# A change to a kernel

A Trainium2 kernel in raw Bass. Each change is traced through the code before it is run; then its result is given, and at the end why.

## The inputs

From the reference program:

~~~python
kernel_name = 'mk_dlrm_tower_d1_rec_r8_325c94'
~~~

The reference program's inputs, by name, type and shape:

~~~text
dense_ctx: float32 [2048, 16]
ids: int32 [2048, 40]
tbl_0: float32 [12500, 64]
tbl_1: float32 [1250, 64]
tbl_2: float32 [1250, 64]
tbl_3: float32 [125000, 64]
tbl_4: float32 [1250, 64]
tbl_5: float32 [12500, 64]
tbl_6: float32 [125000, 64]
tbl_7: float32 [1000, 64]
tbl_8: float32 [1000, 64]
tbl_9: float32 [125000, 64]
tbl_10: float32 [12500, 64]
tbl_11: float32 [1250, 64]
tbl_12: float32 [12500, 64]
tbl_13: float32 [1250, 64]
tbl_14: float32 [1000, 64]
tbl_15: float32 [1250, 64]
tbl_16: float32 [1250, 64]
tbl_17: float32 [1250, 64]
tbl_18: float32 [1250, 64]
tbl_19: float32 [1250, 64]
tbl_20: float32 [1000, 64]
tbl_21: float32 [1000, 64]
tbl_22: float32 [1250, 64]
tbl_23: float32 [1000, 64]
tbl_24: float32 [1250, 64]
tbl_25: float32 [12500, 64]
tbl_26: float32 [12500, 64]
tbl_27: float32 [1250, 64]
tbl_28: float32 [1250, 64]
tbl_29: float32 [12500, 64]
tbl_30: float32 [1250, 64]
tbl_31: float32 [1000, 64]
tbl_32: float32 [1000, 64]
tbl_33: float32 [1000, 64]
tbl_34: float32 [1000, 64]
tbl_35: float32 [1250, 64]
tbl_36: float32 [1250, 64]
tbl_37: float32 [1000, 64]
tbl_38: float32 [1000, 64]
tbl_39: float32 [1250, 64]
W_top1: float32 [796, 512]
b_top1: float32 [512]
W_top2: float32 [512, 256]
b_top2: float32 [256]
W_top3: float32 [256, 1]
L0_rec_W: float32 [780, 64, 64]
~~~

## The kernel

This version passes the check below.

~~~python
import concourse.bass as bass
import concourse.mybir as mybir
import numpy as np
from contextlib import ExitStack
B, F, D, DENSE = 2048, 40, 64, 16
N1, N2 = 512, 256
P128 = 128
SIZES = (512, 512, 512, 512)
GROUPS = len(SIZES)
GB = max(SIZES)
FIRST_ROW = [sum(SIZES[:_g]) for _g in range(GROUPS)]
TILES = [_s // P128 for _s in SIZES]
PAIRS = F // 2
JP = 4
J0 = PAIRS - JP
B_ROWS = 16
B_PAIRS = 2 * B_ROWS * 2 * JP
B_KEYS = B_ROWS + 1
REST_PAIRS, REST_COLS = 4 * (JP - 1), D
ORDER = list(range(F))
for _a, _b in ((31, 35), (23, 36), (21, 39)):
    ORDER[_a], ORDER[_b] = _b, _a
HOT_ROWS, HOT_TILES, HOT_CUT = 125, 8, 112
HOT_IDS, HOT_TABLES = J0, J0 + 2 * JP
def row_items(k):
    last = J0 if k < B_KEYS else PAIRS
    out = [("b", k)] if k < B_KEYS else []
    out += [("a", k, jp) for jp in range(last - 1, k, -1)]
    return out + ([("d", k)] if k % 4 == 0 else [])
A_US, DVE_US, ACT_US, HOT_US = 1.33, 1.15, 3.83, 42.0
RAMP_TO, A_LAST = 10, 8
def ramp_units(a_items, b_items):
    here = {k: max(HOT_US, 14.0 + 10.4 * (J0 - k)) for k in range(PAIRS)}
    out, a, i, now, act = [], 0, 0, HOT_US, HOT_US
    while a_items[a][1] >= RAMP_TO:
        a_here, b_here = here[a_items[a][1]], here[b_items[i][1]]
        if b_here <= now and act <= now + DVE_US:
            out.append((b_items[i], True))
            i, act, now = i + 1, max(act, now + DVE_US) + ACT_US, now + DVE_US
        elif a_here <= now:
            out.append((a_items[a], False))
            a, now = a + 1, now + A_US
        elif b_here <= now:
            out.append((b_items[i], False))
            i, now = i + 1, now + 2 * DVE_US
        else:
            now = min(a_here, b_here)
    a0, i0 = a, i
    apart = (len(a_items) - A_LAST - a0) / (len(b_items) - i0)
    while a < len(a_items) or i < len(b_items):
        if i < len(b_items) and a >= a0 + apart * (i - i0) and b_items[i][1] >= a_items[a][1]:
            out.append((b_items[i], i % 6 != 5))
            i += 1
        else:
            out.append((a_items[a], False))
            a += 1
    return out
def group_units(g):
    a_items = [item for k in reversed(range(PAIRS)) for item in row_items(k) if item[0] != "b"]
    b_items = [("b", k, t) for k in reversed(range(B_KEYS)) for t in range(TILES[g])]
    if g == 0:
        return [item for item, _ in ramp_units(a_items, b_items)]
    out, i = [], 0
    for a, item in enumerate(a_items):
        out.append(item)
        while i < len(b_items) and a >= 2 + 1.74 * i:
            out.append(b_items[i])
            i += 1
    return out
GROUP_UNITS = [group_units(_g) for _g in range(GROUPS)]
U0 = [sum(len(_u) for _u in GROUP_UNITS[:_g]) for _g in range(GROUPS + 1)]
UNITS = [(_g, _u) for _g in range(GROUPS) for _u in GROUP_UNITS[_g]]
TOTAL = len(UNITS)
A_AT = [_n for _n in range(TOTAL) if UNITS[_n][1][0] != "b"]
B_AT = [_n for _n in range(TOTAL) if UNITS[_n][1][0] == "b"]
A_INDEX = {_n: _a for _a, _n in enumerate(A_AT)}
B_INDEX = {_n: _b for _b, _n in enumerate(B_AT)}
A_ITEMS = [_u for _u in GROUP_UNITS[0] if _u[0] != "b"]
A_COUNT = len(A_ITEMS)
QUADS = (A_COUNT + 1) // 2
D_AT = [_n for _n in range(TOTAL) if UNITS[_n][1][0] == "d"]
PART = 32
PART_ENDS = (QUADS - PART, QUADS)
ZB_TILE = 2 * len(PART_ENDS)
ZT = ZB_TILE + 3
H2 = ZB_TILE - 2
RAMP_SUMS = [_act for _u, _act in ramp_units(A_ITEMS, [_u for _u in GROUP_UNITS[0] if _u[0] == "b"]) if _u[0] == "b"]
POOL_FROM = 110
B0 = [sum(B_KEYS * _t for _t in TILES[:_g]) for _g in range(GROUPS + 1)]
def z_part(q):
    part = sum(q >= end for end in PART_ENDS)
    return part, q - (PART_ENDS[part - 1] if part else 0)
def z_place(block, half):
    part, at = z_part(block // 4)
    return 32 * (block % 4) + at, 2 * part + half
def j_fields(k):
    return 2 * JP if k < B_ROWS else 2 * (JP - 1)
def z_column(k):
    return 4 * JP * (B_ROWS - 1 - k) if k < B_ROWS else B_PAIRS
def quad_units(q):
    g, x = divmod(q, QUADS)
    return [A_AT[g * A_COUNT + a] for a in range(2 * x, min(2 * x + 2, A_COUNT))]
def quads_before(a):
    if a < P_SLOTS:
        return 0
    g, x = divmod(a - P_SLOTS, A_COUNT)
    return g * QUADS + x // 2 + 1
def strip_ends(x, strip):
    if x == QUADS - 2 and A_COUNT % 2:
        return strip > 1
    return x + 1 in PART_ENDS
def unit_pairs(item):
    k = item[1]
    if item[0] == "d":
        return [(0, 1, 2 * k, 2 * k + 1, False, 0), (0, 0, 2 * k + 2, 2 * k + 3, True, 1),
                (1, 0, 2 * k + 4, 2 * k + 5, False, 0), (1, 1, 2 * k + 6, 2 * k + 7, True, 1)]
    return [(b, h, 2 * k + b, 2 * item[2] + h, False, b) for b in range(2) for h in range(2)]
def on_act(i):
    if i < len(RAMP_SUMS):
        return RAMP_SUMS[i]
    return UNITS[B_AT[i]][1][1] == B_ROWS or i % 6 != 5
def on_pool(i):
    return B_AT[i] >= POOL_FROM and not on_act(i)
def act_sums(i):
    return sum(on_act(x) for x in range(i))
def pool_sums(i):
    return sum(on_pool(x) for x in range(i))
def dve_sums(i):
    return i - act_sums(i) - pool_sums(i)
def v_slot(g, k):
    return 2 * J0 + k - J0 if k >= J0 else g % 2 * J0 + k
U_SLOTS, P_SLOTS, PB_SLOTS, STAGE_SLOTS = 3, 8, 3, 4
HOT_SLOTS = P_SLOTS
LAG = 3
HALF = GB // 2
MLP_STEPS = N1 // P128 + N2 // P128 + 1
W_COLS, WB_COLS = 2 * D, 2 * JP * D
CHUNK, W_SLOTS = 10 * W_COLS, 3
def w_layout(g):
    at, place = 0, {}
    for unit in GROUP_UNITS[g]:
        item = unit[:2] if unit[0] == "b" else unit
        if item in place:
            continue
        cols = D * j_fields(item[1]) if item[0] == "b" else W_COLS
        if at % CHUNK + cols > CHUNK:
            at += CHUNK - at % CHUNK
        place[item] = at
        at += cols
    return place, -(-at // CHUNK)
W_PLACES = [w_layout(_g) for _g in range(min(GROUPS, 2))]
W_LOADS = [W_PLACES[min(_g, 1)][1] for _g in range(GROUPS)]
CHUNKS = [(_g, _x) for _g in range(GROUPS) for _x in range(W_LOADS[_g])]
W_SETS = [0, W_LOADS[0], W_LOADS[0] + W_LOADS[1]]
def w_of(n):
    g, unit = UNITS[n]
    at = W_PLACES[min(g, 1)][0][unit[:2] if unit[0] == "b" else unit]
    return sum(W_LOADS[:g]) + at // CHUNK, at % CHUNK
W_LAST, W_FIRST = {}, {}
for _n in range(TOTAL):
    W_LAST[w_of(_n)[0]] = _n
    W_FIRST.setdefault(w_of(_n)[0], _n)
W_CUTS, W_APART, CONSTS_AT = 4, 2, W_SLOTS + 6
def cut_at(c, cut):
    if c < W_SLOTS:
        return 0
    first = W_LAST[c - W_SLOTS] + 1
    return min(first + W_APART * cut, W_FIRST[c] - 8) if cut else first
J_LAST = [max(_n for _n in range(TOTAL) if UNITS[_n][0] == _g and UNITS[_n][1][1] >= J0) for _g in range(GROUPS)]
def gathers(m):
    return 0 if m < JP else 2 * TILES[m // PAIRS]
def stage_index(m):
    g, r = divmod(m, PAIRS)
    return g * (PAIRS - JP) + r - JP
def ring_count(m):
    g, r = divmod(m, PAIRS)
    if r < JP:
        return sum(gathers(x * PAIRS + r) for x in range(g + 1))
    return sum(gathers(x) for x in range(m + 1)
               if x % PAIRS >= JP and (stage_index(m) - stage_index(x)) % STAGE_SLOTS == 0)
RUN_END, TIES_US, RAMP_UNITS = JP + 4, 40.0, 60
HOT_STEPS = [("tr", 0, 0)] + [s for _r in range(1, JP) for s in (("tr", 0, _r), ("back", 0, _r - 1))] + [("back", 0, JP - 1)]
MLP_APART = 10
def red_at(q):
    late = 1 if q % QUADS == PART_ENDS[0] else 0
    return min(quad_units(q)[-1] + LAG + 0.1 + late, TOTAL - 0.4 + 0.0001 * q)
def ztr_at(g, x):
    return B_AT[B0[g + 1] - 1] + 7.2 - 8 * x
def mlp_at(g, m):
    at = red_at((g + 1) * QUADS - 1)
    return at + 0.01 * (m + 1) if g == GROUPS - 1 else int(at) + 8.6 + MLP_APART * m
def pair_needed(step):
    return step[1] * PAIRS + PAIRS - 1 - UNITS[step[2]][1][1]
def mix_at(n):
    g, (_, k) = UNITS[n]
    free = quads_before(A_INDEX[n])
    return max(n - 4, TR_UNIT[g * PAIRS + PAIRS - 1 - k] + 0.31, red_at(free - 1) + 0.01 if free else 0)
def tr_before(m):
    before = stage_index(m) - STAGE_SLOTS
    if m % PAIRS < JP or before < 0:
        return 0
    return before // (PAIRS - JP) * PAIRS + before % (PAIRS - JP) + JP + 1
def stage_free(m, transposed):
    return transposed >= tr_before(m) and (m % PAIRS or m < 2 * PAIRS or transposed >= 0)
SUM_US = 3.0
STEP_US = {"main": 0.885, "red": 0.885, "tr": 0.65, "ztr": 1.0}
GATHER_US, PAUSE_US, REST_US, LAND_US = 1.25, 0.2, 0.6, 6.0
SPACE_US = (1.5, 1.6, 1.7, 1.8)
def step_us(step):
    if step[0] == "mlp":
        return 6.15 if step[2] < 4 else 3.6 if step[2] < 6 else 0.7
    return STEP_US[step[0]]
def schedule():
    steps = [(n, ("main", UNITS[n][0], n)) for n in range(TOTAL)]
    steps += [(red_at(q), ("red", *divmod(q, QUADS))) for q in range(GROUPS * QUADS)]
    steps += [(ztr_at(g, x), ("ztr", g, x)) for g in range(GROUPS) for x in range(2)]
    steps += [(mlp_at(g, m), ("mlp", g, m)) for g in range(GROUPS) for m in range(MLP_STEPS)]
    steps = [s for _, s in sorted(steps, key=lambda x: x[0])]
    landed, end = {}, 5.0
    for m in range(RUN_END):
        end += gathers(m) * GATHER_US
        landed[m] = end + 2.2
    owed, sums = [], []
    out, marks, count, now, due, pair = list(HOT_STEPS), [], {"main": 0, "red": 0, "mlp": 0, "ztr": 0}, HOT_US, TIES_US, JP
    issued, pool = RUN_END, end
    for at, step in enumerate(steps):
        if step[0] == "main":
            need = pair_needed(step)
            while pair <= need:
                while pair not in landed:
                    marks.append(None)
                    due = max(due, now) + GATHER_US + REST_US
                    pool = max(pool + GATHER_US, due)
                    if len(marks) == sum(gathers(m) for m in range(RUN_END, issued + 1)):
                        landed[issued] = pool + LAND_US
                        issued += 1
                now = max(now, landed[pair]) + STEP_US["tr"] + (1.3 if pair == need else 0)
                out.append(("tr", *divmod(pair, PAIRS)))
                pair += 1
        if pair < issued and landed[pair] <= now and (pair < 2 * PAIRS or count["main"] >= U0[pair // PAIRS - 1] + 4):
            out.append(("tr", *divmod(pair, PAIRS)))
            now += STEP_US["tr"]
            pair += 1
        out.append(step)
        now += step_us(step)
        count[step[0]] += 1
        if step[0] == "main" and UNITS[step[2]][1][0] == "b" and on_pool(B_INDEX[step[2]]):
            owed.append((now + 2.0, B_INDEX[step[2]]))
        while owed and owed[0][0] <= now:
            sums.append((owed.pop(0)[1], len(marks)))
            pool = max(pool, now) + SUM_US
        room = int(step_us(steps[at + 1]) / 1.9) if at + 1 < len(steps) else 0
        room = max(room, 1 + int((now - due) / SPACE_US[0]) if count["main"] < RAMP_UNITS else 0)
        if due > now + (0.9 if room > 1 else 0):
            continue
        for extra in range(max(room, 1)):
            if issued == GROUPS * PAIRS or step[0] == "ztr" or not stage_free(issued, pair):
                break
            marks.append(None if extra else (step[0], count[step[0]]))
            if count["main"] < RAMP_UNITS:
                pool, due = max(pool + GATHER_US + PAUSE_US, now), due + SPACE_US[0]
            else:
                pool = max(pool + GATHER_US, now + 1.9 * extra)
                if extra + 1 >= room:
                    due = max(now + 1.9 * extra - 1.0, due) + SPACE_US[issued // PAIRS]
            if len(marks) == sum(gathers(m) for m in range(RUN_END, issued + 1)):
                landed[issued] = pool + LAND_US
                issued += 1
    sums += [(i, len(marks)) for _, i in owed]
    return out, marks, sums
PE_STEPS, GATHER_MARKS, POOL_SUMS = schedule()
TR_UNIT, _units = [], 0
for _s in PE_STEPS:
    if _s[0] == "main":
        _units += 1
    elif _s[0] == "tr":
        TR_UNIT.append(_units - 0.5 + 0.0001 * len(TR_UNIT))
U_USES = [s for s in PE_STEPS if s[0] != "red"]
U_AT = {s: k for k, s in enumerate(U_USES)}
def act_order():
    steps = [(TR_UNIT[m] + 0.3, ("v", 0, m)) for m in range(PAIRS)]
    steps += [(TR_UNIT[min(r + 1, JP - 1)] + 0.30005 + 0.00001 * r, ("vn", 0, r)) for r in range(JP)]
    steps += [(red_at(g * QUADS + end - 1) + 0.00001, ("z", g, p)) for g in range(GROUPS)
              for p, end in enumerate(PART_ENDS)]
    steps += [(B_AT[i] + 1.5 + 0.2 * j, ("sum", i, j)) for i in range(len(B_AT)) if on_act(i)
              for j in range(2 * j_fields(UNITS[B_AT[i]][1][1]))]
    steps += [(ztr_at(g, x) + 0.00001, ("zb", g, x)) for g in range(GROUPS) for x in range(2)]
    steps += [(mlp_at(g, m) + 0.00001, ("mlp", g, m)) for g in range(GROUPS) for m in range(MLP_STEPS)]
    return [s for _, s in sorted(steps, key=lambda x: x[0])]
ACT_STEPS = act_order()
Z_STEPS = [s for s in ACT_STEPS if s[0] in ("z", "zb")]
Z_COUNT = {s: n + 1 for n, s in enumerate(Z_STEPS)}
def z_tiles(step):
    if step[0] == "z":
        return (2 * step[2], 2 * step[2] + 1)
    return () if step[2] else (ZB_TILE, ZB_TILE + 1)
def build(nc, ids, ids_hot, tables, dense, w_units, w1, b1, w2, b2, w3, y):
    fp32, i32 = mybir.dt.float32, mybir.dt.int32
    ALU = mybir.AluOpType
    ACT = mybir.ActivationFunctionType
    AX = mybir.AxisListType
    ctx = ExitStack()
    with ctx:
        def sb(name, shape, dt=fp32):
            return ctx.enter_context(nc.sbuf_tensor(name, shape, dt))
        def sem(name):
            return ctx.enter_context(nc.semaphore(name))
        V = sb("V", [P128, 2 * J0 + JP, GB])
        VN = sb("VN", [P128, 2, GB // P128, WB_COLS])
        wf = sb("wf", [P128, W_SLOTS, CHUNK])
        P = sb("P", [P128, P_SLOTS, 2, GB])
        PB = sb("PB", [P128, PB_SLOTS, 2, WB_COLS])
        zB = sb("zB", [P128, GB // P128, B_PAIRS + REST_COLS])
        z = sb("z", [P128, ZT, GB])
        w1s = sb("w1s", [P128, ZT, N1])
        w2s = sb("w2s", [P128, N1 // P128, N2])
        w3s = sb("w3s", [P128, N2 // P128])
        b1s = sb("b1s", [P128, N1 // P128])
        b2s = sb("b2s", [P128, N2 // P128])
        h1 = sb("h1", [P128, N1 // P128, GB])
        stage = sb("stage", [P128, STAGE_SLOTS, GB // P128, P128])
        idx = sb("idx", [P128, B // P128, F], i32)
        ident = sb("ident", [P128, P128])
        sel = sb("sel", [P128, 63])
        ranks = sb("ranks", [P128, HOT_TILES])
        rest = sb("rest", [P128, 512])
        Ups = ctx.enter_context(nc.psum_tensor("Ups", [P128, U_SLOTS, 2, 512], fp32))
        Zps = ctx.enter_context(nc.psum_tensor("Zps", [P128, 2, 512], fp32))
        idx_loaded = sem("idx_loaded")
        idx_rest = sem("idx_rest")
        rested = sem("rested")
        consts_loaded = sem("consts_loaded")
        ranks_made = sem("ranks_made")
        ids_loaded = [sem(f"ids_loaded{n}") for n in range(2)]
        ids_zeroed = sem("ids_zeroed")
        ids_spread = sem("ids_spread")
        hot_loaded = [sem(f"hot_loaded{n}") for n in range(JP)]
        hot_made = sem("hot_made")
        hot_read = sem("hot_read")
        back_done = sem("back_done")
        vn_done = sem("vn_done")
        ident_zeroed = sem("ident_zeroed")
        ident_ready = sem("ident_ready")
        sel_zeroed = sem("sel_zeroed")
        sel_ready = sem("sel_ready")
        gathered = [sem(f"gathered{n}") for n in range(STAGE_SLOTS)]
        natural = [sem(f"natural{n}") for n in range(JP)]
        wf_loaded = [sem(f"wf_loaded{n}") for n in range(W_SLOTS)]
        dense_loaded = sem("dense_loaded")
        tr_done = sem("tr_done")
        main_done = sem("main_done")
        red_done = sem("red_done")
        ztr_done = sem("ztr_done")
        mlp_done = sem("mlp_done")
        mul_done = sem("mul_done")
        sums_act = sem("sums_act")
        sums_dve = sem("sums_dve")
        sums_pool = sem("sums_pool")
        halved = sem("halved")
        rest_zeroed = sem("rest_zeroed")
        v_done = sem("v_done")
        v_copied = sem("v_copied")
        mixed = [sem(f"mixed{n}") for n in range(2)]
        z_done = sem("z_done")
        mlp_out = sem("mlp_out")
        y_written = sem("y_written")
        block = ctx.enter_context(nc.Block())
        def wait(eng, s, value):
            if value > 0:
                eng.wait_ge(s, value)
        def natural_rows(m, t):
            g, r = divmod(m, PAIRS)
            if r < JP:
                at = P128 * (JP - 1 - r)
                return VN[:, g % 2, t, at:at + P128]
            return stage[:, stage_index(m) % STAGE_SLOTS, t, :]
        def wait_v(eng, m):
            if m < PAIRS:
                eng.wait_ge(v_done, m + 1)
            else:
                eng.wait_ge(v_copied, m - PAIRS + 1)
        def landed(m):
            r = m % PAIRS
            return natural[r] if r < JP else gathered[stage_index(m) % STAGE_SLOTS]
        def hot(n):
            return P[:HOT_ROWS, n % HOT_SLOTS, :, :]
        def hot_table(eng, r, f):
            j = 2 * (JP - 1 - r) + f
            table = tables[ORDER[2 * J0 + j]].rearrange("(p k) e -> p (k e)", k=HOT_TILES)
            for rows in (slice(0, HOT_CUT), slice(HOT_CUT, HOT_ROWS)):
                eng.dma_start(V[rows, HOT_TABLES + j, :], table[rows, :]).then_inc(hot_loaded[r], 16)
        @block.sync
        def _(sp):
            sp.dma_start(idx[:, :TILES[0], :], ids[:, :TILES[0], :]).then_inc(idx_loaded, 16)
            for r in range(JP):
                j = 2 * (JP - 1 - r)
                if r < 2:
                    ends = (j, j + 2) if r == 0 else (0, j + 2)
                    sp.wait_ge(ids_zeroed, r + 1)
                    sp.dma_start(V[0:P128:32, HOT_IDS + ends[0]:HOT_IDS + ends[1], :].bitcast(i32),
                                 ids_hot[ends[0]:ends[1], :].partition_broadcast(4)).then_inc(ids_loaded[r], 16)
                hot_table(sp, r, 1)
            sp.dma_start(idx[:, TILES[0]:, :], ids[:, TILES[0]:, :]).then_inc(idx_rest, 16)
            mixes = 0
            def mix(n):
                g, (_, k) = UNITS[n]
                a, rows = A_INDEX[n], SIZES[g]
                wait_v(sp, g * PAIRS + PAIRS - 1 - k)
                wait(sp, red_done, quads_before(a))
                lo, hi = slice(0, D), slice(D, 2 * D)
                for to, b, source, at in ((hi, 0, hi, k), (lo, 0, lo, k + 1), (lo, 1, hi, k + 2), (hi, 1, lo, k + 3)):
                    sp.dma_start(P[to, a % P_SLOTS, b, :rows], V[source, v_slot(g, at), :rows]
                                 ).then_inc(mixed[D_AT.index(n) % 2], 16)
            for c, (group, load) in enumerate(CHUNKS):
                while mixes < len(D_AT) and mix_at(D_AT[mixes]) < cut_at(c, 0):
                    mix(D_AT[mixes])
                    mixes += 1
                if c >= W_SLOTS:
                    sp.wait_ge(main_done, cut_at(c, 0))
                if c == CONSTS_AT:
                    for dst, src in (
                        (w1s[:, :, :], w1),
                        (w2s[:, :, :], w2.rearrange("(k p) n -> p k n", p=P128)),
                        (w3s[:, :], w3),
                        (b1s[:, :], b1),
                        (b2s[:, :], b2),
                    ):
                        sp.dma_start(dst, src).then_inc(consts_loaded, 16)
                for g in range(GROUPS):
                    if c == w_of(J_LAST[g])[0] + 4:
                        t0, at = FIRST_ROW[g] // P128, B_PAIRS + REST_PAIRS
                        wait(sp, ztr_done, 2 * g)
                        sp.wait_ge(rest_zeroed, 1)
                        sp.dma_start(zB[:, :TILES[g], at:at + DENSE], dense[:, t0:t0 + TILES[g], :]
                                     ).then_inc(dense_loaded, 16)
                x = W_SETS[min(group, 1)] + load
                for cut in range(W_CUTS):
                    at = cut * CHUNK // W_CUTS
                    while mixes < len(D_AT) and mix_at(D_AT[mixes]) < cut_at(c, cut):
                        mix(D_AT[mixes])
                        mixes += 1
                    if c >= W_SLOTS and cut:
                        sp.wait_ge(main_done, cut_at(c, cut))
                    sp.dma_start(wf[:, c % W_SLOTS, at:at + CHUNK // W_CUTS],
                                 w_units[:, x * CHUNK + at:x * CHUNK + at + CHUNK // W_CUTS]
                                 ).then_inc(wf_loaded[c % W_SLOTS], 16)
            for n in D_AT[mixes:]:
                mix(n)
            sp.wait_ge(y_written, 16 * GROUPS)
        @block.gpsimd
        def _(pool):
            pool.memset(ident[:, :], 0.0).then_inc(ident_zeroed, 1)
            pool.wait_ge(ident_zeroed, 1)
            pool.affine_select(out=ident[:, :], in_=ident[:, :], compare_op=ALU.not_equal, fill=1.0, base=0,
                               pattern=[[-1, P128]], channel_multiplier=1).then_inc(ident_ready, 1)
            pool.iota(ranks[:, :], pattern=[[1, HOT_TILES]], base=0, channel_multiplier=HOT_TILES,
                      allow_small_or_imprecise_dtypes=True).then_inc(ranks_made, 1)
            pool.wait_ge(idx_loaded, 16)
            pool.wait_ge(ident_ready, 1)
            marks, rests, issued, summed = iter(GATHER_MARKS), 0, 0, 0
            def row_sums(i):
                n = B_AT[i]
                g, (_, k, t) = UNITS[n]
                at = z_column(k)
                pool.wait_ge(mul_done, n + 1)
                wait(pool, ztr_done, 2 * g)
                p = PB[:, i % PB_SLOTS, :, :].rearrange("p b (j e) -> p (b j) e", e=D)
                adds = 5 * pool_sums(i)
                for s in range(6):
                    e = D >> s + 1
                    if s:
                        pool.wait_ge(halved, adds + s)
                    if s < 5:
                        pool.tensor_tensor(p[:, :, :e], p[:, :, :e], p[:, :, e:2 * e], ALU.add).then_inc(halved, 1)
                pool.tensor_tensor(zB[:, t, at:at + 4 * JP], p[:, :, 0], p[:, :, 1], ALU.add).then_inc(sums_pool, 1)
            for m in range(JP, GROUPS * PAIRS):
                g, r = divmod(m, PAIRS)
                if m == PAIRS:
                    pool.wait_ge(idx_rest, 16)
                if r == 0 and g > 1:
                    pool.wait_ge(mul_done, U0[g - 1])
                wait(pool, tr_done, tr_before(m))
                for t in range(TILES[g]):
                    for f in range(2):
                        while m >= RUN_END and summed < len(POOL_SUMS) and POOL_SUMS[summed][1] <= issued:
                            row_sums(POOL_SUMS[summed][0])
                            summed += 1
                        issued += m >= RUN_END
                        mark = next(marks) if m >= RUN_END else None
                        if mark:
                            kind, count = mark
                            pool.wait_ge({"main": main_done, "red": red_done, "mlp": mlp_done}[kind], count)
                        elif m >= RUN_END:
                            rests += 1
                            pool.memset(rest[:, :] if m >= PAIRS else rest[:, :P128], 0.0).then_inc(rested, 1)
                            pool.wait_ge(rested, rests)
                        field = ORDER[2 * (PAIRS - 1 - r) + f]
                        pool.indirect_dma_start(
                            out=natural_rows(m, t)[:, D * f:D * f + D], out_offset=None, in_=tables[field][:, :],
                            in_offset=bass.IndirectOffsetOnAxis(
                                ap=idx[:, FIRST_ROW[g] // P128 + t, field:field + 1], axis=0),
                        ).then_inc(landed(m), 16)
            for i, _ in POOL_SUMS[summed:]:
                row_sums(i)
        @block.scalar
        def _(act):
            for r in range(JP):
                hot_table(act, r, 0)
            for step in ACT_STEPS:
                kind, g, x = step
                if kind == "sum":
                    n = B_AT[g]
                    (group, (_, k, t)) = UNITS[n]
                    b, j = divmod(x, j_fields(k))
                    at = z_column(k) + x
                    if x == 0:
                        act.wait_ge(mul_done, n + 1)
                        wait(act, ztr_done, 2 * group)
                    p = PB[:, g % PB_SLOTS, b, D * j:D * j + D]
                    last = act.activation(p, p, ACT.Copy, accum_out=zB[:, t, at:at + 1])
                    if x == 2 * j_fields(k) - 1:
                        last.then_inc(sums_act, 1)
                    continue
                rows = SIZES[g]
                if kind == "v":
                    slot = U_AT[("tr", g, x)] % U_SLOTS
                    act.wait_ge(tr_done, x + 1)
                    act.copy(V[:, v_slot(g, PAIRS - 1 - x), :rows], Ups[:, slot, 0, :rows]).then_inc(v_done, 1)
                elif kind == "vn":
                    slot = U_AT[("back", 0, x)] % U_SLOTS
                    at = P128 * (JP - 1 - x)
                    act.wait_ge(back_done, x + 1)
                    act.copy(VN[:, 0, :, at:at + P128],
                             Ups[:, slot, 0, :].rearrange("p (t e) -> p t e", e=P128)).then_inc(vn_done, 1)
                elif kind == "z":
                    act.wait_ge(red_done, g * QUADS + PART_ENDS[x])
                    if g:
                        act.wait_ge(mlp_done, (g - 1) * MLP_STEPS + 4)
                    if g and 2 * x == H2:
                        act.wait_ge(y_written, 16 * g)
                    act.copy(z[:, 2 * x:2 * x + 2, :rows], Zps[:, :, :rows]).then_inc(z_done, 1)
                elif kind == "zb":
                    slot = U_AT[("ztr", g, x)] % U_SLOTS
                    act.wait_ge(ztr_done, 2 * g + 2 - x)
                    if g:
                        act.wait_ge(mlp_done, (g - 1) * MLP_STEPS + 4)
                    if x:
                        act.copy(z[:, ZT - 1, :HALF], Ups[:, slot, 0, :HALF]).then_inc(z_done, 1)
                    else:
                        act.copy(z[:, ZB_TILE:ZB_TILE + 2, :rows], Ups[:, slot, :, :rows]).then_inc(z_done, 1)
                else:
                    slot = U_AT[("mlp", g, x)] % U_SLOTS
                    out, halves = Ups[:, slot, 0, :rows], Ups[:, slot, :, :HALF]
                    if g == 0 and x == 0:
                        act.wait_ge(consts_loaded, 16 * 5)
                    act.wait_ge(mlp_done, g * MLP_STEPS + x + 1)
                    if x < 4:
                        act.activation(h1[:, x, :].rearrange("p (b n) -> p b n", n=HALF), halves, ACT.Relu,
                                       bias=b1s[:, x:x + 1]).then_inc(mlp_out, 1)
                    elif x < 6:
                        act.activation(z[:, H2 + x - 4, :rows], out, ACT.Relu, bias=b2s[:, x - 4:x - 3]
                                       ).then_inc(mlp_out, 1)
                    else:
                        act.copy(z[:, H2, :P128], out[:, :P128]).then_inc(mlp_out, 1)
                        act.wait_ge(mlp_out, (g + 1) * MLP_STEPS)
                        act.dma_start(y[FIRST_ROW[g]:FIRST_ROW[g] + rows, :].rearrange("(t n) o -> t (n o)", n=P128),
                                      z[0:P128:32, H2, :P128]).then_inc(y_written, 16)
        @block.vector
        def _(dve):
            first = HOT_TABLES - 2
            dve.memset(V[:, first:HOT_TABLES, :], 0.0).then_inc(ids_zeroed, 1)
            dve.memset(V[:, HOT_IDS:first, :], 0.0).then_inc(ids_zeroed, 1)
            dve.memset(zB[:, :, B_PAIRS:], 0.0).then_inc(rest_zeroed, 1)
            dve.memset(sel[:, :], 0.0).then_inc(sel_zeroed, 1)
            dve.wait_ge(sel_zeroed, 1)
            dve.memset(sel[:, 31:32], 1.0).then_inc(sel_ready, 1)
            dve.wait_ge(ranks_made, 1)
            for r in range(JP):
                j = HOT_IDS + 2 * (JP - 1 - r)
                if r < 2:
                    dve.wait_ge(ids_loaded[r], 16)
                spread = V[:, j:j + 2, :].bitcast(i32)
                dve.stream_shuffle(spread, spread, [0] * 32).then_inc(ids_spread, 1)
                dve.wait_ge(ids_spread, r + 1)
                dve.wait_ge(hot_loaded[r], 16 * 4)
                for x in range(HOT_TILES):
                    n = HOT_TILES * r + x
                    before, last = divmod(n - HOT_SLOTS, HOT_TILES)
                    if n >= HOT_SLOTS and last == HOT_TILES - 1:
                        dve.wait_ge(tr_done, before + 1)
                    elif n >= HOT_SLOTS:
                        dve.wait_ge(hot_read, (HOT_TILES - 1) * before + last + 1)
                    dve.tensor_scalar(hot(n), V[:HOT_ROWS, j:j + 2, :].bitcast(i32), ranks[:HOT_ROWS, x:x + 1], None,
                                      ALU.is_equal).then_inc(hot_made, 1)
            def row_sums(n):
                g, (_, k, t) = UNITS[n]
                i = B_INDEX[n]
                at = z_column(k)
                dve.wait_ge(mul_done, n + 1)
                wait(dve, ztr_done, 2 * g)
                fields = j_fields(k)
                dve.tensor_reduce(zB[:, t, at:at + 2 * fields].rearrange("p (b j) -> p b j", b=2),
                                  PB[:, i % PB_SLOTS, :, :D * fields].rearrange("p b (j e) -> p b j e", e=D), AX.X, ALU.add
                                  ).then_inc(sums_dve, 1)
            owed, copied = None, PAIRS
            for n in range(TOTAL):
                while copied < GROUPS * PAIRS and TR_UNIT[copied] < n:
                    g, r = divmod(copied, PAIRS)
                    slot = U_AT[("tr", g, r)] % U_SLOTS
                    dve.wait_ge(tr_done, copied + 1)
                    if r < JP:
                        dve.wait_ge(mul_done, J_LAST[g - 1] + 1)
                    elif g > 1:
                        dve.wait_ge(mul_done, U0[g - 1])
                    dve.tensor_copy(V[:, v_slot(g, PAIRS - 1 - r), :SIZES[g]], Ups[:, slot, 0, :SIZES[g]]
                                    ).then_inc(v_copied, 1)
                    copied += 1
                g, unit = UNITS[n]
                rows, slot, k = SIZES[g], U_AT[("main", g, n)] % U_SLOTS, unit[1]
                dve.wait_ge(main_done, n + 1)
                if unit[0] == "b":
                    i = B_INDEX[n] - PB_SLOTS
                    if i >= 0 and on_act(i):
                        dve.wait_ge(sums_act, act_sums(i + 1))
                    elif i >= 0 and on_pool(i):
                        dve.wait_ge(sums_pool, pool_sums(i + 1))
                    elif i >= 0:
                        dve.wait_ge(sums_dve, dve_sums(i + 1))
                    if B_INDEX[n] == 0:
                        dve.wait_ge(vn_done, JP)
                    cols = D * j_fields(k)
                    v = VN[:, g % 2, unit[2]:unit[2] + 1, WB_COLS - cols:].to_broadcast([P128, 2, cols])
                    dve.tensor_tensor(PB[:, B_INDEX[n] % PB_SLOTS, :, :cols], Ups[:, slot, :, :cols], v, ALU.mult
                                      ).then_inc(mul_done, 1)
                else:
                    p = P[:, A_INDEX[n] % P_SLOTS, :, :rows]
                    if unit[0] == "d":
                        v = p
                        mix, turn = D_AT.index(n) % 2, D_AT.index(n) // 2
                        dve.wait_ge(mixed[mix], 16 * 4 * (turn + 1))
                    else:
                        jp = v_slot(g, unit[2])
                        v = V[:, jp:jp + 1, :rows].to_broadcast([P128, 2, rows])
                        wait(dve, red_done, quads_before(A_INDEX[n]))
                    dve.tensor_tensor(p, Ups[:, slot, :, :rows], v, ALU.mult).then_inc(mul_done, 1)
                if owed is not None:
                    row_sums(owed)
                owed = None
                if unit[0] == "b" and not on_act(B_INDEX[n]) and not on_pool(B_INDEX[n]):
                    owed = n
        @block.tensor
        def _(pe):
            pe.wait_ge(ident_ready, 1)
            pe.wait_ge(sel_ready, 1)
            def wait_slot(step):
                at = U_AT[step] - U_SLOTS
                if at < 0:
                    return
                kind, g, x = U_USES[at]
                if kind == "main":
                    pe.wait_ge(mul_done, x + 1)
                elif kind == "tr":
                    wait_v(pe, g * PAIRS + x)
                elif kind == "back":
                    pe.wait_ge(vn_done, x + 1)
                elif kind == "ztr":
                    pe.wait_ge(z_done, Z_COUNT[("zb", g, x)])
                else:
                    pe.wait_ge(mlp_out, g * MLP_STEPS + x + 1)
            for step in PE_STEPS:
                kind, g, x = step
                size = SIZES[g]
                if kind != "red":
                    wait_slot(step)
                    slot = U_AT[step] % U_SLOTS
                if kind == "tr" and (g, x) < (0, JP):
                    j = HOT_TABLES + 2 * (JP - 1 - x)
                    pe.wait_ge(hot_loaded[x], 16 * 4)
                    for c in range(HOT_TILES):
                        n = HOT_TILES * x + c
                        pe.wait_ge(hot_made, n + 1)
                        for f in range(2):
                            last = pe.matmul(Ups[D * f:D * f + D, slot, 0, :], V[:HOT_ROWS, j + f, D * c:D * c + D],
                                             hot(n)[:, f, :], start=c == 0, stop=c == HOT_TILES - 1)
                        if c < HOT_TILES - 1:
                            last.then_inc(hot_read, 1)
                    last.then_inc(tr_done, 1)
                elif kind == "back":
                    pe.wait_ge(v_done, x + 1)
                    for t in range(TILES[0]):
                        last = pe.transpose(Ups[:, slot, 0, P128 * t:P128 * (t + 1)],
                                            V[:, v_slot(0, PAIRS - 1 - x), P128 * t:P128 * (t + 1)], ident[:, :])
                    last.then_inc(back_done, 1)
                elif kind == "tr":
                    m = g * PAIRS + x
                    pe.wait_ge(landed(m), 16 * ring_count(m))
                    for t in range(TILES[g]):
                        last = pe.transpose(Ups[:, slot, 0, P128 * t:P128 * (t + 1)], natural_rows(m, t), ident[:, :])
                    last.then_inc(tr_done, 1)
                elif kind == "main":
                    unit = UNITS[x][1]
                    k = unit[1]
                    c, at = w_of(x)
                    pe.wait_ge(wf_loaded[c % W_SLOTS], 16 * W_CUTS * (c // W_SLOTS + 1))
                    wait_v(pe, g * PAIRS + PAIRS - 1 - k)
                    for strip in range(4):
                        out = slice(32 * strip, 32 * strip + 32)
                        for b in range(2):
                            rows = slice(D * b, D * b + D)
                            if unit[0] == "b":
                                r0 = P128 * unit[2] + 32 * strip
                                cols = D * j_fields(k)
                                last = pe.matmul(Ups[out, slot, b, :cols], V[rows, v_slot(g, k), r0:r0 + 32],
                                                 wf[rows, c % W_SLOTS, at:at + cols], start=True, stop=True)
                            else:
                                bank, pair = b, k
                                if unit[0] == "d":
                                    bank = int(b == strip // 2)
                                    pair = k + 2 * bank + b
                                last = pe.matmul(Ups[out, slot, bank, :size],
                                                 wf[rows, c % W_SLOTS, at + 32 * strip:at + 32 * strip + 32],
                                                 V[rows, v_slot(g, pair), :size], start=True, stop=True)
                    last.then_inc(main_done, 1)
                elif kind == "red":
                    part, at = z_part(x)
                    units = quad_units(g * QUADS + x)
                    pe.wait_ge(mul_done, units[-1] + 1)
                    if at == 0:
                        copied = ("z", g, part - 1) if part else ("z", g - 1, len(PART_ENDS) - 1)
                        wait(pe, z_done, Z_COUNT.get(copied, 0))
                    for strip in range(2 * len(units)):
                        a = A_INDEX[units[strip // 2]]
                        out = slice(32 * strip, 32 * strip + 32)
                        for h in range(2):
                            rows = slice(D * h, D * h + D)
                            last = pe.matmul(Zps[out, h, :size], sel[rows, 31 - at:63 - at],
                                             P[rows, a % P_SLOTS, strip % 2, :size],
                                             start=at == 0, stop=strip_ends(x, strip))
                    last.then_inc(red_done, 1)
                elif kind == "ztr":
                    end = B0[g] + TILES[g] if x else B0[g + 1]
                    pe.wait_ge(sums_act, act_sums(end))
                    wait(pe, sums_dve, dve_sums(end))
                    wait(pe, sums_pool, pool_sums(end))
                    if x:
                        pe.wait_ge(dense_loaded, 16 * (g + 1))
                        for t in range(TILES[g]):
                            out, cols = slice(D * (t // 2), D * (t // 2) + D), slice(P128 * (t % 2), P128 * (t % 2) + P128)
                            last = pe.matmul(Ups[out, slot, 0, cols], zB[:, t, B_PAIRS:], ident[:, :], start=True, stop=True)
                    else:
                        for h in range(2):
                            for t in range(TILES[g]):
                                last = pe.transpose(Ups[:, slot, h, P128 * t:P128 * (t + 1)],
                                                    zB[:, t, P128 * h:P128 * (h + 1)], ident[:, :])
                    last.then_inc(ztr_done, 1)
                elif x < 4:
                    if x == 0:
                        pe.wait_ge(consts_loaded, 16 * 5)
                    cols = slice(P128 * x, P128 * (x + 1))
                    tiles = [(s, k) for s in Z_STEPS if s[1] == g for k in z_tiles(s)]
                    for n, (s, k) in enumerate(tiles):
                        if x == 0:
                            pe.wait_ge(z_done, Z_COUNT[s])
                        for b in range(2):
                            pe.matmul(Ups[:, slot, b, :HALF], w1s[:, k, cols], z[:, k, HALF * b:HALF * b + HALF],
                                      start=n == 0, stop=False)
                    if x == 0:
                        pe.wait_ge(z_done, Z_COUNT[("zb", g, 1)])
                    for b in range(2):
                        rows = slice(D * b, D * b + D)
                        last = pe.matmul(Ups[:, slot, b, :HALF], w1s[rows, ZT - 1, cols], z[rows, ZT - 1, :HALF],
                                         start=False, stop=True)
                    last.then_inc(mlp_done, 1)
                elif x < 6:
                    for k in range(4):
                        if x == 4:
                            pe.wait_ge(mlp_out, g * MLP_STEPS + k + 1)
                        last = pe.matmul(Ups[:, slot, 0, :size], w2s[:, k, P128 * (x - 4):P128 * (x - 3)],
                                         h1[:, k, :size], start=k == 0, stop=k == 3)
                    last.then_inc(mlp_done, 1)
                else:
                    for k in range(2):
                        pe.wait_ge(mlp_out, g * MLP_STEPS + 5 + k)
                        for t in range(TILES[g]):
                            last = pe.matmul(Ups[32 * t:32 * t + 1, slot, 0, :P128], w3s[:, k:k + 1],
                                             z[:, H2 + k, P128 * t:P128 * (t + 1)], start=k == 0, stop=k == 1)
                    last.then_inc(mlp_done, 1)
def kernel(**inputs):
    import concourse.bacc as bacc
    from concourse.bass_utils import run_bass_kernel_spmd
    W = np.asarray(inputs["L0_rec_W"])
    W1 = np.asarray(inputs["W_top1"])
    first = {}
    for i in range(F):
        first[i] = sum(F - 1 - a for a in range(i)) - i - 1
    def pair(a, b):
        i, j = min(ORDER[a], ORDER[b]), max(ORDER[a], ORDER[b])
        return first[i] + j, ORDER[a] > ORDER[b]
    wu = np.zeros((2, D, W_SETS[-1] * CHUNK), W.dtype)
    w1 = np.zeros((P128, ZT, N1), W1.dtype)
    for g, (places, _) in enumerate(W_PLACES):
        for item, at in places.items():
            at += W_SETS[g] * CHUNK
            if item[0] == "b":
                for b in range(2):
                    for j in range(j_fields(item[1])):
                        n, swapped = pair(2 * item[1] + b, F - j_fields(item[1]) + j)
                        wu[b, :, at + D * j:at + D * j + D] = W[n].T if swapped else W[n]
            else:
                for _, half, i, j, turned, rows in unit_pairs(item):
                    n, swapped = pair(i, j)
                    wu[rows, :, at + D * half:at + D * half + D] = W[n].T if turned != swapped else W[n]
    for n, item in enumerate(A_ITEMS):
        for block, half, i, j, _, _ in unit_pairs(item):
            row, tile = z_place(2 * n + block, half)
            w1[row, tile] = W1[pair(i, j)[0]]
    for k in range(B_KEYS):
        for b in range(2):
            for j in range(j_fields(k)):
                at = z_column(k) + j_fields(k) * b + j
                w1[at % P128, ZB_TILE + at // P128] = W1[pair(2 * k + b, F - j_fields(k) + j)[0]]
    pairs = F * (F - 1) // 2
    w1[REST_PAIRS:REST_PAIRS + DENSE, ZT - 1] = W1[pairs:]
    w1[REST_COLS:, ZT - 1] = w1[:REST_COLS, ZT - 1]
    arrays = {
        "ids_hot": np.ascontiguousarray(np.asarray(inputs["ids"])[:GB, ORDER[2 * J0:]].T),
        "ids": np.ascontiguousarray(np.asarray(inputs["ids"]).reshape(B // P128, P128, F).transpose(1, 0, 2)),
        "dense": np.ascontiguousarray(
            np.asarray(inputs["dense_ctx"]).reshape(B // P128, P128, DENSE).transpose(1, 0, 2)),
        "w_units": wu.reshape(P128, W_SETS[-1] * CHUNK),
        "w1": w1,
        "b1": np.ascontiguousarray(np.asarray(inputs["b_top1"]).reshape(-1, P128).T),
        "w2": np.ascontiguousarray(inputs["W_top2"]),
        "b2": np.ascontiguousarray(np.asarray(inputs["b_top2"]).reshape(-1, P128).T),
        "w3": np.ascontiguousarray(np.asarray(inputs["W_top3"]).reshape(-1, P128).T),
    }
    for f in range(F):
        arrays[f"tbl_{f}"] = np.ascontiguousarray(inputs[f"tbl_{f}"])
    nc = bacc.Bacc("TRN2", target_bir_lowering=False, num_devices=1)
    t = {k: nc.dram_tensor(k, a.shape, mybir.dt.from_np(a.dtype), kind="ExternalInput").ap()
         for k, a in arrays.items()}
    y = nc.dram_tensor("y", [B, 1], mybir.dt.float32, kind="ExternalOutput").ap()
    build(nc, t["ids"], t["ids_hot"], [t[f"tbl_{f}"] for f in range(F)], t["dense"], t["w_units"], t["w1"], t["b1"],
          t["w2"], t["b2"], t["w3"], y)
    r = run_bass_kernel_spmd(nc, [arrays], core_ids=[0])
    return r.results[0]["y"]
~~~

## The check

Each version is built for the chip and then run in the instruction-level simulator with its race detector on. The run must end, and the outputs must be finite and agree with the reference within bounds. A version can fail by a data race, a semaphore race, a deadlock, NaN or inf, wrong values, a read of memory that it has not written, or a refusal by the build. The simulator fills memory that was never written with NaN and refuses most reads of bytes that still belong to an earlier tile. The race detector takes semaphore waits and drains, with what follows from them, as order. Queue order serves between TensorE's matmuls and transposes, except in the row-tile case below; on another engine it does not order a compute instruction's write after an earlier compute instruction's read, whatever the distance. It also counts as data races, when nothing orders them, two engines on one PSUM bank and 32-partition quadrant, reads included; two matmuls from different row tiles of one tiling mode into one bank and quadrant; and two Pool instructions in which different Q7 cores both read or both write the same 16 partitions, the cores being counted from each operand's start partition. A wait on an engine's compute instruction covers its earlier compute instructions. Most reads of SBUF or PSUM bytes last written under another tensor's name are refused, padding included.

## Change 1, to the kernel above

~~~diff
--- before.py
+++ after.py
@@ -21,7 +21,8 @@
 for _a, _b in ((31, 35), (23, 36), (21, 39)):
     ORDER[_a], ORDER[_b] = _b, _a
 HOT_ROWS, HOT_TILES, HOT_CUT = 125, 8, 112
-HOT_IDS, HOT_TABLES = J0, J0 + 2 * JP
+V_RING = 20
+HOT_IDS, HOT_TABLES = V_RING - 2 * JP, V_RING - 4 * JP
 def row_items(k):
     last = J0 if k < B_KEYS else PAIRS
     out = [("b", k)] if k < B_KEYS else []
@@ -128,7 +129,7 @@
 def dve_sums(i):
     return i - act_sums(i) - pool_sums(i)
 def v_slot(g, k):
-    return 2 * J0 + k - J0 if k >= J0 else g % 2 * J0 + k
+    return V_RING + k - J0 if k >= J0 else (J0 * g + J0 - 1 - k) % V_RING
 U_SLOTS, P_SLOTS, PB_SLOTS, STAGE_SLOTS = 3, 8, 3, 4
 HOT_SLOTS = P_SLOTS
 LAG = 3
@@ -180,7 +181,7 @@
                if x % PAIRS >= JP and (stage_index(m) - stage_index(x)) % STAGE_SLOTS == 0)
 RUN_END, TIES_US, RAMP_UNITS = JP + 4, 40.0, 60
 HOT_STEPS = [("tr", 0, 0)] + [s for _r in range(1, JP) for s in (("tr", 0, _r), ("back", 0, _r - 1))] + [("back", 0, JP - 1)]
-MLP_APART = 10
+MLP_APART = 24
 def red_at(q):
     late = 1 if q % QUADS == PART_ENDS[0] else 0
     return min(quad_units(q)[-1] + LAG + 0.1 + late, TOTAL - 0.4 + 0.0001 * q)
@@ -201,7 +202,13 @@
         return 0
     return before // (PAIRS - JP) * PAIRS + before % (PAIRS - JP) + JP + 1
 def stage_free(m, transposed):
-    return transposed >= tr_before(m) and (m % PAIRS or m < 2 * PAIRS or transposed >= 0)
+    return transposed >= tr_before(m)
+def v_before(m):
+    g, r = divmod(m, PAIRS)
+    if r < JP:
+        return J_LAST[g - 1] + 1 if g else 0
+    back = r - JP - V_RING + J0 * g
+    return U0[back // J0 + 1] if back >= 0 else 0
 SUM_US = 3.0
 STEP_US = {"main": 0.885, "red": 0.885, "tr": 0.65, "ztr": 1.0}
 GATHER_US, PAUSE_US, REST_US, LAND_US = 1.25, 0.2, 0.6, 6.0
@@ -237,7 +244,7 @@
                 now = max(now, landed[pair]) + STEP_US["tr"] + (1.3 if pair == need else 0)
                 out.append(("tr", *divmod(pair, PAIRS)))
                 pair += 1
-        if pair < issued and landed[pair] <= now and (pair < 2 * PAIRS or count["main"] >= U0[pair // PAIRS - 1] + 4):
+        if pair < issued and landed[pair] <= now and count["main"] >= v_before(pair) + (4 if pair >= PAIRS else 0):
             out.append(("tr", *divmod(pair, PAIRS)))
             now += STEP_US["tr"]
             pair += 1
@@ -305,13 +312,13 @@
             return ctx.enter_context(nc.sbuf_tensor(name, shape, dt))
         def sem(name):
             return ctx.enter_context(nc.semaphore(name))
-        V = sb("V", [P128, 2 * J0 + JP, GB])
+        V = sb("V", [P128, V_RING + JP, GB])
         VN = sb("VN", [P128, 2, GB // P128, WB_COLS])
         wf = sb("wf", [P128, W_SLOTS, CHUNK])
         P = sb("P", [P128, P_SLOTS, 2, GB])
         PB = sb("PB", [P128, PB_SLOTS, 2, WB_COLS])
         zB = sb("zB", [P128, GB // P128, B_PAIRS + REST_COLS])
-        z = sb("z", [P128, ZT, GB])
+        z2 = sb("z", [P128, 2, ZT, GB])
         w1s = sb("w1s", [P128, ZT, N1])
         w2s = sb("w2s", [P128, N1 // P128, N2])
         w3s = sb("w3s", [P128, N2 // P128])
@@ -521,7 +528,7 @@
                     if x == 2 * j_fields(k) - 1:
                         last.then_inc(sums_act, 1)
                     continue
-                rows = SIZES[g]
+                rows, z = SIZES[g], z2[:, g % 2, :, :]
                 if kind == "v":
                     slot = U_AT[("tr", g, x)] % U_SLOTS
                     act.wait_ge(tr_done, x + 1)
@@ -534,16 +541,16 @@
                              Ups[:, slot, 0, :].rearrange("p (t e) -> p t e", e=P128)).then_inc(vn_done, 1)
                 elif kind == "z":
                     act.wait_ge(red_done, g * QUADS + PART_ENDS[x])
-                    if g:
-                        act.wait_ge(mlp_done, (g - 1) * MLP_STEPS + 4)
-                    if g and 2 * x == H2:
-                        act.wait_ge(y_written, 16 * g)
+                    if g > 1:
+                        act.wait_ge(mlp_done, (g - 1) * MLP_STEPS)
+                    if g > 1 and 2 * x == H2:
+                        act.wait_ge(y_written, 16 * (g - 1))
                     act.copy(z[:, 2 * x:2 * x + 2, :rows], Zps[:, :, :rows]).then_inc(z_done, 1)
                 elif kind == "zb":
                     slot = U_AT[("ztr", g, x)] % U_SLOTS
                     act.wait_ge(ztr_done, 2 * g + 2 - x)
-                    if g:
-                        act.wait_ge(mlp_done, (g - 1) * MLP_STEPS + 4)
+                    if g > 1:
+                        act.wait_ge(mlp_done, (g - 1) * MLP_STEPS)
                     if x:
                         act.copy(z[:, ZT - 1, :HALF], Ups[:, slot, 0, :HALF]).then_inc(z_done, 1)
                     else:
@@ -567,8 +574,8 @@
                                       z[0:P128:32, H2, :P128]).then_inc(y_written, 16)
         @block.vector
         def _(dve):
-            first = HOT_TABLES - 2
-            dve.memset(V[:, first:HOT_TABLES, :], 0.0).then_inc(ids_zeroed, 1)
+            first = HOT_IDS + 2 * JP - 2
+            dve.memset(V[:, first:first + 2, :], 0.0).then_inc(ids_zeroed, 1)
             dve.memset(V[:, HOT_IDS:first, :], 0.0).then_inc(ids_zeroed, 1)
             dve.memset(zB[:, :, B_PAIRS:], 0.0).then_inc(rest_zeroed, 1)
             dve.memset(sel[:, :], 0.0).then_inc(sel_zeroed, 1)
@@ -608,10 +615,7 @@
                     g, r = divmod(copied, PAIRS)
                     slot = U_AT[("tr", g, r)] % U_SLOTS
                     dve.wait_ge(tr_done, copied + 1)
-                    if r < JP:
-                        dve.wait_ge(mul_done, J_LAST[g - 1] + 1)
-                    elif g > 1:
-                        dve.wait_ge(mul_done, U0[g - 1])
+                    wait(dve, mul_done, v_before(copied))
                     dve.tensor_copy(V[:, v_slot(g, PAIRS - 1 - r), :SIZES[g]], Ups[:, slot, 0, :SIZES[g]]
                                     ).then_inc(v_copied, 1)
                     copied += 1
@@ -669,7 +673,7 @@
                     pe.wait_ge(mlp_out, g * MLP_STEPS + x + 1)
             for step in PE_STEPS:
                 kind, g, x = step
-                size = SIZES[g]
+                size, z = SIZES[g], z2[:, g % 2, :, :]
                 if kind != "red":
                     wait_slot(step)
                     slot = U_AT[step] % U_SLOTS
~~~

### Trace

1. The diff, in order.
- `V_RING = 20`, `HOT_IDS` 16 -> 12, `HOT_TABLES` 24 -> 4: slots of `V` that hold start-up ids and tables.
- `v_slot`: keys below `J0` move to a 20-slot ring, keys from `J0` up to slots 20..23.
- `MLP_APART` 10 -> 24: unit positions of the MLP steps.
- `stage_free` loses a clause; `v_before` is new; the `tr` placement test uses it.
- `V` becomes 24 slots; `z` becomes `z2` with two copies, picked by `g % 2` in the scalar and tensor blocks.
- ACT `z` and `zb` waits on `mlp_done` and `y_written` loosen by one group.
- DVE memset bounds follow `HOT_IDS`; the DVE copy waits on `v_before(copied)`.

2. Constants. PAIRS = 20, J0 = 16. A items: sum of 15-k over k = 0..15 is 120, plus 3 for k = 17 and 18, plus 5 `d` = 128. QUADS = 64, PART_ENDS = (32, 64), ZB_TILE = 4, ZT = 7, H2 = 2, MLP_STEPS = 7. B items per group are 17*4 = 68, so U0 = 0, 196, 392, 588, 784.

3. Space. `V` loses 12 slots of 2 KiB (24 KiB); `z2` adds 7*2 = 14 KiB. The total shrinks.

4. Start-up regions. Ids take slots 12..19 and tables 4..11. The first memset covers `first` = 12+8-2 = 18, so 18..19, then 12..17. For r = 0, `ends = (6, 8)` loads slots 18..19 after `ids_zeroed` 1; r = 1 loads 12..17 after 2. These agree, and names and bytes are still `V`.

5. Can group 0's transposes overwrite live tables or ids? `v_slot(0, k) = 15 - k = r - 4`. r = 4..7 go to slots 0..3, which are free. r = 8 goes to slot 4, a table; ACT first does `act.wait_ge(tr_done, x + 1)` = 9, and PE's hot matmuls of r = 0..3 precede that transpose, so their reads are covered. Their table DMAs were awaited through `hot_loaded`. r = 16 goes to slot 12, an id slot: PE waited `hot_made` up to 32 in tr 3, so the DVE reads are done. r = 19 goes to slot 15. r = 0..3 use 20..23, outside both regions. Closed.

6. Ring reuse in later groups. Copy number c = 16g + r - 4 lands in c % 20 and replaces c - 20. Group 1, r = 4: c = 16, slot 16, `back` = -4, no `mul_done` wait; the old content is ids, and `tr_done` 25 follows PE's `hot_made` waits. Group 1, r = 8: c = 20, slot 0, `back` = 0, wait `mul_done` U0[1] = 196. That covers every group 0 product, hence PE reads through `main_done` and mix DMAs through `mixed`. Group 3, r = 19: `back` = 63-20 = 43, group 2, wait U0[3] = 588. All readers of the replaced copy are covered.

7. Does the copy's wait block DVE on its own later product? A `tr` placed early needs `count["main"] >= v_before(pair) + 4`. A forced one occurs when a main of group g needs it, with at least U0[g] mains placed. For group g, c - 20 lies in groups g-2 and g-1, so `v_before` is at most U0[g]. `TR_UNIT` is units - 0.5, so DVE copies it after exactly that many products were issued. No cycle arises. For r below 4, J_LAST[g-1]+1 is at most U0[g] as well.

8. Pool side. The removed clause `transposed >= 0` was always true. The wait `mul_done` U0[g-1] before a group's first gather needs only earlier groups' pairs. Closed.

9. MLP placement. For g below 3, `mlp_at` = U0[g+1] + 10.6 + 24m; the last is +154.6, within group g+1's 196 units and in order. `h1` writes of the next group wait on a later `mlp_done`, so they come after PE's reads.

10. Is each `z2` copy free before it is written? z of group g reuses group g-2's copy. `mlp_done >= (g-1)*7` means all seven steps of groups 0..g-2 finished, so PE's reads are done. In group 0 and 1 the copies are fresh. `z` is assigned in both loops before any use; the `sum` branch continues earlier without it. Data ordering from PE holds.

11. The y DMA's read of `z[0:P128:32, H2, :P128]`. ACT issues it with `.then_inc(y_written, 16)` after mlp step 6. The intended protection is `if g > 1 and 2 * x == H2: act.wait_ge(y_written, 16 * (g - 1))`. For g = 2 this waits for 16, meant as group 0's DMA. Which DMAs are in flight then? ACT order by key: y of group 0 at 196+154.6 = 350.6; z(1,1) at 391+3.1 = 394.1 with no y wait now; y of group 1 at 392+154.6 = 546.6; z(2,1) at 587+3.1 = 590.1 with the wait for 16.

12. Does anything hold y of group 1 until y of group 0 has landed? Step `mlp` x = 6 waits on `mlp_done` and on `mlp_out`, both engine counts. The other `y_written` wait is SP's at the very end for 64. Formerly z(1,1) waited for 16 before the second y DMA could be issued, so one was in flight at a time; that wait went. Now both DMAs add to one semaphore with no wait between them, and the wait for 16 can be met by group 1's increments or a mixture.

13. Does one issuing queue order them? The Trainium skill's page "DMA: Bandwidth & Descriptors" says completion is not FIFO per issuing engine, and warns that two in-flight DMAs sharing one semaphore let a wait pass before the earlier one landed; it asks for one semaphore per in-flight slot. So the increments are not ordered. g = 3 repeats it: wait 32 with three DMAs issued. The same gap leaves the z(2,1) write unproved against y 0's read, but that rests on the same ambiguous wait.

14. Of the other shared DMA semaphores, `dense_loaded` is gated by `ztr_done` and `wf_loaded` by `main_done`. Only `y_written` lost its gate.

15. Forecast: the ring and doubled z hold, but the wait on `y_written` at z(2,1) can be met by different DMAs' increments on every schedule, as the code order fixes it. A semaphore race is expected first; a data race on tiles 2 and 3 of `z2` is its second face.

Verdict before the run: it fails with a semaphore race (chance of passing: 10 in 100).

### Result

The version failed with a semaphore race.

~~~text
SemaphoreRace: Activation (I-6938) waits for semaphore $150 y_written >= 16, which can be met by Activation (I-5690) (incremented it to 16) and also by Activation (I-6743) (incremented it to 32): on hardware the wait may pass after either.
~~~

## Trying a fix

Steps 11 to 13 found it: the wait for `y_written` >= 16 at z(2,1) is I-6938, group 0's y DMA is I-5690, and group 1's is I-6743. The repair gates each y DMA on its predecessor's landing; z(3,1) has the same slip.

~~~diff
--- before.py
+++ after.py
@@ -571,4 +571,5 @@
                         act.copy(z[:, H2, :P128], out[:, :P128]).then_inc(mlp_out, 1)
                         act.wait_ge(mlp_out, (g + 1) * MLP_STEPS)
+                        wait(act, y_written, 16 * g)
                         act.dma_start(y[FIRST_ROW[g]:FIRST_ROW[g] + rows, :].rearrange("(t n) o -> t (n o)", n=P128),
                                       z[0:P128:32, H2, :P128]).then_inc(y_written, 16)
~~~

Before group g's y DMA, ACT waits for 16 * g, all that was issued, so one DMA is in flight. Group 1's increments then follow those that z(2,1) counts; z(3,1) and SP's 64 are settled alike. No cycle arises, since the earlier DMA needs nothing later, and no space is added. The remaining risk is a second fault, hidden behind the race, in the `V` ring or in group 3; steps 5 to 10 make that unlikely. Chance of passing: 88 in 100.

The patched version passed the check.

The run confirms that `wait(act, y_written, 16 * g)` ends the race, and the whole version passes; it was not run on a chip. The patch cures the fault by keeping one y DMA in flight. It gives up the overlap of successive y DMAs, and the `y_written` waits at z(2,1) and z(3,1) now ask only for counts that ACT already awaited. Group 3's new wait is not needed: the only wait after it is SP's 64, which counts every increment of `y_written` and so was never open to this race, contrary to what the try says of it. A version without that wait was not run.

## Why change 1 failed

The Trainium skill's page "DMA: Bandwidth & Descriptors" lets a HWDGE DMA on k engines add 16 - k at once. Four source partitions allow k of at most 4, so two DMAs can give 24 before any data is confirmed. Formerly z(1,1) kept them apart. The chip is unprotected: the copy could overwrite tile `H2` under the first DMA's read. The run stopped at the semaphore race and showed no wrong value, and the schedule keys of group 0's y DMA and of z(2,1) lie about 240 units apart, which is no guarantee of order.

The trace in hindsight. Steps 11 to 13 decided it: the schedule keys 350.6, 546.6 and 590.1 recount correctly. Step 15 is false in "a data race on tiles 2 and 3 of `z2`": the DMA reads `z[0:P128:32, H2, :P128]` with H2 = 2, so tile 2 alone is at risk from it; PE's reads of both tiles are covered by the wait on `mlp_done`. The patched version orders that overwrite, since ACT waits for group 0's y DMA before it issues group 1's, ahead of z(2,1). Its pass with one wait added also supports steps 3 to 10, on the ring, the ids and tables, and the doubled `z`, as far as this checker tests them.

To carry over. When a buffer is doubled and its reuse wait moved back one group, check whether the old wait also kept the DMAs on one semaphore apart; a wait for less than all the increments needs every increment that it does not count to be ordered after the wait, or after the increments that it counts. Giving each copy its own semaphore can do this, and so can making a later DMA wait until the earlier ones have landed; a wait for the full count needs neither.
